# A change to a kernel

A Trainium2 kernel in raw Bass. Each change is traced through the code before it is run; then its result is given, and at the end why.

## The inputs

The reference program's inputs, by name, type and shape:

~~~text
L0_attn_a_x: float32 [32, 256, 128]
L0_attn_a_Wq: float32 [128, 128]
L0_attn_a_Wk: float32 [128, 128]
L0_attn_a_Wq2: float32 [128, 128]
L0_attn_a_Wk2: float32 [128, 128]
L0_attn_a_Wv: float32 [128, 128]
L0_attn_a_Wproj: float32 [128, 128]
L0_attn_b_W_charge: float32 [1, 128]
L0_attn_b_b_charge: float32 [1]
L0_attn_b_W_shell: float32 [64, 128]
L0_attn_b_b_shell: float32 [64]
L0_attn_b_omega: float32 [32, 64]
L0_attn_b_rff_bias: float32 [32]
L0_attn_b_W_combine: float32 [64, 320]
L0_attn_b_W_v: float32 [128, 128]
L0_attn_b_b_v: float32 [128]
L0_attn_b_W_out: float32 [128, 128]
L0_attn_b_b_out: float32 [128]
L0_attn_b_log_temp: float32 []
L0_ffn_centroids: float32 [8, 128]
L0_ffn_ln_g: float32 [128]
L0_ffn_ln_b: float32 [128]
L0_ffn_w1: float32 [8, 128, 512]
L0_ffn_b1: float32 [8, 512]
L0_ffn_w2: float32 [8, 512, 128]
L0_ffn_b2: float32 [8, 128]
~~~

## The kernel

This version passes the check below. Parts that the changes do not touch are left out, as marked.

~~~python
import math
from contextlib import ExitStack
import concourse.bass as bass
from concourse import mybir
F32 = mybir.dt.float32
BF16 = mybir.dt.bfloat16
I32 = mybir.dt.int32
U32 = mybir.dt.uint32
ALU = mybir.AluOpType
ACT = mybir.ActivationFunctionType
AX = mybir.AxisListType
P = 128
D = 128
B, T = 32, 256
TOKENS = B * T
TILES = TOKENS // P
PER = T // P
H = 16
DH = D // H
E = 8
CAP = TOKENS // E
F = 512
FC = F // P
SLOTS = CAP // P
# ... lines 25 to 28 left out
GROUP = 4
PASSES = 8
CANDS = 15
TAKEN = -1.5e38
ROUND = 1.5 * 2.0**23
TWO_PI = (6.28125, 0.0019350051879882812, 3.0199159819567e-07)
PI = 3.1415925
ROOM = 1
def wait_apart(eng, semaphore, value, passed):
    eng.wait_ge(semaphore, value)
    eng.sem_inc(passed, 1)
class Chain:
    def __init__(self, eng, sem):
        self.eng, self.sem, self.n = eng, sem, 0
# ... lines 43 to 48 left out
    def sem(name):
        used.append(nc.alloc_semaphore(name))
        return used[-1]
# ... lines 52 to 66 left out
        norm_rows = nc.dram_tensor("norm_rows", (TOKENS, D), F32, kind="Internal").ap()
        ffn_rows = nc.dram_tensor("ffn_rows", (TOKENS, D), F32, kind="Internal").ap()
# ... lines 69 to 99 left out
def statistics(nc, sem, k, tag, twice=False):
    with ExitStack() as ctx:
        def sb(name, shape, dt=F32):
            return ctx.enter_context(nc.sbuf_tensor(f"{name}_{tag}", shape, dt))
# ... lines 104 to 145 left out
        def sb(name, shape, dt=F32):
            return ctx.enter_context(nc.sbuf_tensor(f"{name}_aa", shape, dt))
        def ps(name):
            return ctx.enter_context(nc.psum_tensor(f"{name}_aa", [P, 512], F32))
# ... lines 150 to 188 left out
        passed = sem("aa_passed")
# ... lines 190 to 214 left out
                def turn(g, par, i, more):
                    if more:
                        queries(g + 1, 1 - par)
# ... lines 218 to 232 left out
                def turn(g, par, i, more):
                    for h in range(H):
                        wait_apart(pool, patt_done, H * g + h + 1, passed)
                        diag = patt[h % 4][:, :].rearrange("p (c q) -> p c q", q=P)[:, 0:3:2, :]
                        pool.affine_select(out=diag, in_=diag, pattern=[[0, 2], [1, P]], compare_op=ALU.is_ge,
                                           fill=0.0, base=0, channel_multiplier=-1).then_inc(masked, 1)
                        if more and h == 8:
                            keys(g + 1, 1 - par)
                        if more and h == 12:
                            queries(g + 1, 1 - par, (spread[par], 256 * i + 256))
# ... lines 243 to 390 left out
def normalise_for_experts(nc, sem, d, k, norm_rows, layer):
# ... lines 392 to 394 left out
    with ExitStack() as ctx:
        def sb(name, shape, dt=F32):
            return ctx.enter_context(nc.sbuf_tensor(f"{name}_{tag}", shape, dt))
        def ps(name):
            return ctx.enter_context(nc.psum_tensor(f"{name}_{tag}", [P, 512], F32))
        k = {**k, "rstd_1": sb("rstd_1", [P, TILES]), "rstd_2": sb("rstd_2", [P, TILES]), "shift_2": sb("shift_2", [P, TILES])}
        statistics(nc, sem, k, tag, twice=True)
        gain = sb("gain", [P, D])
        bias = sb("bias", [P, D])
# ... lines 404 to 408 left out
        p_t = [ps(f"p_t{i}") for i in range(2)]
# ... lines 410 to 420 left out
        rows = norm_rows.rearrange("(n p) d -> p n d", p=P)
# ... lines 422 to 425 left out
        with nc.Block() as block:
            @block.sync
            def _(sp):
# ... lines 429 to 434 left out
                sp.dma_start(bias[:], d["L0_ffn_ln_b"].rearrange("(a d) -> a d", a=1).broadcast_to([P, D])).then_inc(loaded, 16)
                sp.dma_start(cent[:], d["centroids_t"]).then_inc(loaded, 16)
                def turn(g, b, i):
                    sp.wait_ge(norm_done, g + 3)
                    sp.dma_start(rows[:, bass.ds(GROUP * g, GROUP), :], norm[b][:]).then_inc(stored[b], 16)
                plan(sp, turn)
                for counter in stored:
                    sp.wait_ge(counter, ROOM + 16 * (steps // NB))
            @block.vector
            def _(dve):
                dve.wait_ge(loaded, 48)
                def turn(g, b, i):
                    dve.wait_ge(gained_done, g + 1)
                    for j in range(GROUP):
                        n = GROUP * g + j
                        dve.tensor_scalar(raw[b % 2][:, j, :], k["x"][:, n, :], k["rstd_2"][:, bass.ds(n, 1)],
                                          k["shift_2"][:, bass.ds(n, 1)], ALU.mult, ALU.add).then_inc(raw_done, 1)
                    dve.wait_ge(raw_done, GROUP * g + GROUP)
                    dve.wait_ge(norm_done, g + 1)
                    dve.tensor_tensor(gained[b % 2][:], raw[b % 2][:], gain[:, None, :].broadcast_to([P, GROUP, D]),
                                      ALU.mult).then_inc(gained_done, 1)
                plan(dve, turn)
                dve.wait_ge(scored, steps + 2)
                dve.tensor_copy(k["scores"][:, :, :], p_sc[:, :].rearrange("p (n e) -> p e n", e=E)).then_inc(kept, 1)
            @block.gpsimd
            def _(pool):
                pool.wait_ge(loaded, 48)
                def turn(g, b, i):
                    pool.wait_ge(gained_done, g + 3)
                    pool.wait_ge(stored[b], ROOM + 16 * i)
                    pool.wait_ge(turned, g + 1)
                    pool.tensor_tensor(norm[b][:], gained[b % 2][:], bias[:, None, :].broadcast_to([P, GROUP, D]),
                                       ALU.add).then_inc(norm_done, 1)
                plan(pool, turn)
            @block.tensor
            def _(pe):
                pe.wait_ge(loaded, 48)
                def turn(g, b, i):
                    pe.wait_ge(norm_done, g + 3)
                    pe.wait_ge(copied, g + 1)
                    for j in range(GROUP):
                        mm = pe.transpose(p_t[b % 2][:, j * P:(j + 1) * P], norm[b][:, j, :], k["ident"][:])
                    mm.then_inc(turned, 1)
                    pe.wait_ge(copied, g + 3)
                    for j in range(GROUP):
                        mm = pe.matmul(p_sc[:, bass.ds((GROUP * g + j) * E, E)], norm_t[b % 2][:, j, :], cent[:],
                                       start=True, stop=True)
                    mm.then_inc(scored, 1)
                plan(pe, turn)
            @block.scalar
            def _(act):
                def turn(g, b, i):
                    act.wait_ge(raw_done, GROUP * g + GROUP)
                    for j in range(GROUP):
                        n = GROUP * g + j
                        act.activation(k["x"][:, n, :], k["x"][:, n, :], ACT.Identity, bias=k["shift"][:, bass.ds(n, 1)],
                                       scale=k["rstd_1"][:, bass.ds(n, 1)]).then_inc(x_done, 1)
                    act.wait_ge(turned, g + NB + 1)
                    act.wait_ge(scored, g + 1)
                    act.activation(norm_t[b % 2][:], p_t[b % 2][:, :].rearrange("p (j q) -> p j q", j=GROUP),
                                   ACT.Identity).then_inc(copied, 1)
# ... lines 496 to 501 stand in the diff
        def ps(name):
            return ctx.enter_context(nc.psum_tensor(f"{name}_{tag}", [P, 512], F32))
        first_cand = sb("first_cand", [P, CANDS])
        digits = sb("digits", [P, PASSES, CANDS], U32)
        weight = sb("weight", [P, PASSES])
        before = sb("before", [P, P], BF16)
        ones = sb("ones", [P, P], BF16)
        lanes = sb("lanes", [P, P], BF16)
        place = sb("place", [P, TILES, 2, SLOTS], BF16)
        eighth = sb("eighth", [P, 2, SLOTS], BF16)
        ones_f = sb("ones_f", [P, TILES])
        avail = sb("avail", [P, TILES])
        s = sb("s", [P, TILES])
        cand = sb("cand", [P, CANDS], U32)
# ... lines 516 to 539 stand in the diff
        w1 = [sb(f"w1_{i}", [P, F]) for i in range(2)]
        w2 = [sb(f"w2_{i}", [P, FC, D]) for i in range(2)]
        b1 = [sb(f"b1_{i}", [P, FC]) for i in range(2)]
        b2 = [sb(f"b2_{i}", [P, D]) for i in range(2)]
        rows = [sb(f"rows{i}", [P, SLOTS, D]) for i in range(2)]
        rows_t = sb("rows_t", [P, CAP])
        hid = sb("hid", [P, FC, CAP])
# ... lines 547 to 566 stand in the diff
        rt_done = sem(f"rows_turned_{tag}")
        rt_copied = sem(f"rows_t_copied_{tag}")
        up_done = sem(f"up_done_{tag}")
        gelu_done = sem(f"gelu_done_{tag}")
        down_done = sem(f"down_done_{tag}")
        y_copied = sem(f"y_copied_{tag}")
        y_ready = sem(f"y_ready_{tag}")
        scattered = [sem(f"scattered{i}_{tag}") for i in range(2)]
# ... lines 575 to 605 stand in the diff
                    sp.dma_start(b2[par][:], b2_src).then_inc(wl[par], 16)
                plan(sp, turn)
            @block.vector
            def _(dve):
                dve.wait_ge(consts, 16 * 7)
                dve.memset(ones[:], 1.0).then_inc(sv, 1)
# ... lines 612 to 775 stand in the diff
                    for m in range(8):
                        gelu(m)
                    copy_y(0)
                    copy_y(1)
# ... lines 780 to 808 stand in the diff
    per = TILES // steps
    with ExitStack() as ctx:
        buf = [ctx.enter_context(nc.sbuf_tensor(f"buf{i}_{tag}", [P, per, D], F32)) for i in range(4)]
        loaded = [sem(f"rows_loaded{i}_{tag}") for i in range(4)]
        added = sem(f"rows_added_{tag}")
        measured = sem(f"rows_measured_{tag}")
        stored = sem(f"out_stored_{tag}")
        rows = rows_dram.rearrange("(n p) d -> p n d", p=P)
        out_v = out.rearrange("b (t p) d -> p (b t) d", p=P) if out is not None else None
        with nc.Block() as block:
            @block.sync
            def _(sp):
                for g in range(steps):
                    if g >= 4:
                        sp.wait_ge(added, g - 3)
                    sp.dma_start(buf[g % 4][:], rows[:, g * per:(g + 1) * per, :]).then_inc(loaded[g % 4], 16)
            if out is not None:
                @block.scalar
                def _(act):
                    for g in range(steps):
                        act.wait_ge(added, g + 1)
                        act.dma_start(out_v[:, g * per:(g + 1) * per, :], k["x"][:, g * per:(g + 1) * per, :]).then_inc(stored, 16)
                    act.wait_ge(stored, 16 * steps)
            @block.vector
            def _(dve):
                for g in range(steps):
                    dve.wait_ge(loaded[g % 4], 16 * (g // 4) + 16)
                    part = k["x"][:, g * per:(g + 1) * per, :]
                    dve.tensor_tensor(part, part, buf[g % 4][:], ALU.add).then_inc(added, 1)
                    if out is None:
                        dve.wait_ge(added, g + 1)
                        for n in range(g * per, (g + 1) * per):
# ... lines 841 to 851 left out
def features(nc, d, k, sem, values, phases, powers, decay):
    W = FEAT + D
    steps = TILES // GROUP
    with ExitStack() as ctx:
        def sb(name, shape, dt=F32):
            return ctx.enter_context(nc.sbuf_tensor(f"{name}_fe", shape, dt))
        def ps(name):
            return ctx.enter_context(nc.psum_tensor(f"{name}_fe", [P, 512], F32))
# ... lines 860 to 878 left out
        p_t = [ps(f"p_t{i}") for i in range(2)]
# ... lines 880 to 1004 left out
def attend(nc, d, k, sem, values, phases, powers, decay):
    KC = 3
    with ExitStack() as ctx:
        def sb(name, shape, dt=F32):
            return ctx.enter_context(nc.sbuf_tensor(f"{name}_at", shape, dt))
        def ps(name):
            return ctx.enter_context(nc.psum_tensor(f"{name}_at", [P, 512], F32))
# ... lines 1012 to 1033 left out
        p_y = ps("p_y")
# ... lines 1035 to 1054 left out
        passed = sem("at_passed")
# ... lines 1056 to 1060 left out
        with nc.Block() as block:
# ... lines 1062 to 1090 left out
            def _(pe):
# ... lines 1092 to 1094 left out
                def turn(g, par):
# ... lines 1096 to 1115 left out
                    for c in range(3):
                        mm = pe.transpose(p_pt[:, c * P:(c + 1) * P], prob[par][:, c * P:(c + 1) * P], k["ident"][:])
# ... lines 1118 to 1125 left out
                    for t in range(PER):
                        mm = pe.matmul(p_y[:, t * D:(t + 1) * D], o_t[par][:, t * P:(t + 1) * P], w_out[:], start=True, stop=True)
# ... lines 1128 to 1147 left out
            def _(dve):
                def turn(g, par):
# ... lines 1150 to 1152 left out
                    dve.tensor_tensor_reduce(logit[par][:, P:384], p_s[par][:, P:384], decay[:], 1.0, -3.0e38,
                                             ALU.mult, ALU.max, top[par][:, 1:2]).then_inc(l_done, 1)
                    dve.wait_ge(l_done, ROOM + 2 * g + 2)
                    dve.tensor_scalar(ntop[par][:], top[par][:], -1.0, None, ALU.mult).then_inc(n_done, 1)
# ... lines 1157 to 1163 left out
                    for t in range(PER):
                        tile = bass.ds(PER * g + t, 1)
                        xs = k["x"][:, tile, :].rearrange("p a e -> p (a e)")
                        dve.scalar_tensor_tensor(xs, p_y[:, t * D:(t + 1) * D], rmass[par][:, t:t + 1], xs,
                                                 ALU.mult, ALU.add).then_inc(x_done, 1)
                    for t in range(PER):
                        dve.wait_ge(x_done, ROOM + 2 * g + t + 1)
                        tile = bass.ds(PER * g + t, 1)
# ... lines 1172 to 1174 left out
def _layouts(i):
    import numpy as np
    def rope_pair(w):
        t = np.asarray(w).T
        half = np.arange(D).reshape(H, 2, DH // 2)[:, ::-1, :].reshape(D)
        return np.stack([t, t[:, half]], 0)
# ... lines 1181 to 1199 left out
def _constants():
    import numpy as np
    bfloat16 = mybir.dt.np(BF16)
    c = {"c_ident": np.eye(P, dtype=np.float32)}
    inv = 1.0 / 10000.0 ** (np.arange(0, DH, 2, dtype=np.float32) / np.float32(DH))
    freqs = np.outer(np.arange(T, dtype=np.float32), inv.astype(np.float32)).astype(np.float32)
    cos, sin = np.cos(freqs).astype(np.float32).T, np.sin(freqs).astype(np.float32).T
    c["c_rope"] = np.stack([np.tile(np.concatenate([cos, cos]), (H, 1)),
                            np.tile(np.concatenate([sin, -sin]), (H, 1))], 1)
    keys = (np.arange(1, CANDS + 1, dtype=np.uint64) << 28).astype(np.uint32)
    bits = np.where(keys >> 31, keys ^ np.uint32(1 << 31), ~keys)
    c["c_first_cand"] = np.tile(bits.view(np.float32), (P, 1))
    shifts = 28 - 4 * np.arange(PASSES)
    dig = np.stack([(np.arange(1, CANDS + 1, dtype=np.uint64) << int(s)).astype(np.uint32) for s in shifts])
# ... lines 1214 to 1220 stand in the diff
    place[:, :, 1, :] = p[:, None, None]
    c["c_place"] = place.astype(bfloat16)
    c["c_eighth"] = np.tile(np.arange(SLOTS).astype(bfloat16), (P, 2, 1))
    q, m = np.arange(P)[:, None], np.arange(T)[None, :]
    c["c_decay"] = np.exp(np.float32(-0.3) * np.abs(q + P - m).astype(np.float32) / np.float32(10.0)).astype(np.float32)
    c["c_bar"] = np.where(p[:, None] < p[None, :], -1e30, 0.0).astype(bfloat16)
    c["c_ident_b"] = np.eye(P).astype(bfloat16)
    scale = math.sqrt(2.0 / (2 * RFF)) * math.sqrt(math.exp(-0.5))
# ... lines 1229 to 1249 left out
~~~

## The check

Each version is built for the chip and then run in the instruction-level simulator with its race detector on. The run must end, and the outputs must be finite and agree with the reference within bounds. A version can fail by a data race, a semaphore race, a deadlock, NaN or inf, wrong values, a read of memory that it has not written, or a refusal by the build. The simulator fills memory that was never written with NaN and refuses most reads of bytes that still belong to an earlier tile.

## Change 1, to the kernel above

~~~diff
--- before.py
+++ after.py
@@ -496,6 +496,8 @@
                 plan(act, turn)
 def experts(nc, sem, d, k, norm_rows, ffn_rows, layer):
     tag = f"e{layer}"
+    CHUNKS = 8
+    per = TILES // CHUNKS
     with ExitStack() as ctx:
         def sb(name, shape, dt=F32):
             return ctx.enter_context(nc.sbuf_tensor(f"{name}_{tag}", shape, dt))
@@ -516,24 +518,27 @@
         reach = sb("reach", [P, TILES, CANDS], BF16)
         count = sb("count", [P, CANDS])
         passed = sb("passed", [P, CANDS])
-        found_f = sb("found_f", [P, 1])
         found = sb("found", [P, 1], U32)
         prefix = sb("prefix", [P, 1], U32)
         flip = sb("flip", [P, 1], U32)
         above = sb("above", [P, TILES], BF16)
         equal = sb("equal", [P, TILES], BF16)
         total = sb("total", [P, TILES])
+        sure = sb("sure", [P, 1])
         need = sb("need", [P, 1])
         rank = sb("rank", [P, TILES])
         within = sb("within", [P, TILES])
-        chosen = sb("chosen", [P, TILES], BF16)
+        chosen = [sb(f"chosen{i}", [P, TILES], BF16) for i in range(2)]
+        upto = sb("upto", [P, TILES])
+        order = sb("order", [P, TILES])
         slot = sb("slot", [P, TILES])
         slot_i = sb("slot_i", [P, TILES], I32)
         low = sb("low", [P, TILES], I32)
         high = sb("high", [P, TILES], I32)
-        low_f = sb("low_f", [P, TILES])
-        high_f = sb("high_f", [P, TILES])
+        low_b = sb("low_b", [P, TILES], BF16)
+        high_b = sb("high_b", [P, TILES], BF16)
         lane_of = sb("lane_of", [P, TILES, P], BF16)
+        tile_is = sb("tile_is", [P, TILES, 2 * SLOTS], BF16)
         tile_of = sb("tile_of", [P, TILES, 2, SLOTS], BF16)
         tok_hi = sb("tok_hi", [P, SLOTS])
         index = [sb(f"index{i}", [P, SLOTS], U32) for i in range(2)]
@@ -547,20 +552,26 @@
         y = sb("y", [P, SLOTS, D])
         yb = [sb(f"yb{i}", [P, SLOTS, D]) for i in range(2)]
         p_cnt = ps("p_cnt")
-        p_pre = ps("p_pre")
-        p_tot = ps("p_tot")
-        p_idx = ps("p_idx")
+        p_rank = ps("p_rank")
+        p_list = ps("p_list")
         p_t = ps("p_t")
         p_h = [ps(f"p_h{i}") for i in range(2)]
-        p_y = ps("p_y")
+        p_y = [ps(f"p_y{i}") for i in range(2)]
+        p_idx = p_list[:, 2 * TILES:2 * TILES + 2 * SLOTS]
         consts = sem(f"consts_{tag}")
         wl = [sem(f"expert_loaded{i}_{tag}") for i in range(2)]
         reached = sem(f"reached_{tag}")
         counted = sem(f"counted_{tag}")
         sv = sem(f"search_step_{tag}")
+        lv = sem(f"list_step_{tag}")
+        prefixed = sem(f"prefixed_{tag}")
         marked = sem(f"marked_{tag}")
         ranked = sem(f"ranked_{tag}")
-        onehot = sem(f"onehot_{tag}")
+        chosen_done = sem(f"chosen_{tag}")
+        chosen_ranked = sem(f"chosen_ranked_{tag}")
+        slots_done = sem(f"slots_done_{tag}")
+        lanes_done = sem(f"lanes_done_{tag}")
+        tiles_done = sem(f"tiles_done_{tag}")
         listed = sem(f"listed_{tag}")
         index_done = sem(f"index_done_{tag}")
         gathered = [sem(f"gathered{i}_{tag}") for i in range(2)]
@@ -575,31 +586,38 @@
         scatters_seen = sem(f"scatters_seen_{tag}")
         wait_passed = sem(f"passed_{tag}")
         def plan(eng, turn):
-            turn(0, 0, 0, search=True, compute=False)
-            with eng.Fori(0, (E - 2) // 2) as i:
-                turn(2 * i + 1, 1, i, search=True, compute=True)
-                turn(2 * i + 2, 0, i + 1, search=True, compute=True)
-            turn(E - 1, 1, E // 2 - 1, search=False, compute=True)
-            turn(E, 0, E // 2, search=None, compute=True)
-        LINKS = 1 + 6 * PASSES + 2 - 1 + 1 + 6 + 14
+            for e in range(3):
+                turn(e, e % 2, e // 2)
+            with eng.Fori(0, (E - 4) // 2) as i:
+                turn(2 * i + 3, 1, i + 1)
+                turn(2 * i + 4, 0, i + 2)
+            for e in range(E - 1, E + 2):
+                turn(e, e % 2, e // 2)
+        def does(e):
+            if not isinstance(e, int):
+                return True, (e - 1,), True
+            lists = () if e == 0 or e > E - 1 else (e - 1,) if e < E - 1 else (e - 1, e)
+            return e < E - 1, lists, e >= 2
+        MARK_LINKS = 1 + 4 * PASSES + 3 + 1
+        SEARCH_LINKS = MARK_LINKS + 6
+        PREFIXES = PASSES - 2
+        LIST_LINKS = 8
         with nc.Block() as block:
             @block.sync
             def _(sp):
-                for counter in (y_ready, scatters_seen, rt_copied, y_copied, up_done, down_done, rt_done):
-                    sp.sem_inc(counter, ROOM)
                 for dst, src in ((first_cand, "c_first_cand"), (digits, "c_digits"), (weight, "c_weight"),
                                  (before, "c_before"), (lanes, "c_lanes"), (place, "c_place"), (eighth, "c_eighth")):
                     sp.dma_start(dst[:], d[src]).then_inc(consts, 16)
-                def turn(e, par, i, search, compute):
-                    if search is None:
+                def turn(e, par, half):
+                    if isinstance(e, int) and e >= E:
                         return
                     at = bass.ds(e, 1) if not isinstance(e, int) else slice(e, e + 1)
                     w1_src = d["L0_ffn_w1"][at, :, :].rearrange("a p f -> (a p) f")
                     w2_src = d["L0_ffn_w2"][at, :, :].rearrange("a (p c) n -> (a p) c n", c=FC)
                     b1_src = d["L0_ffn_b1"][at, :].rearrange("a (p c) -> (a p) c", c=FC)
                     b2_src = d["L0_ffn_b2"][at, :].broadcast_to([P, D])
-                    if not isinstance(e, int) or e > 0:
-                        sp.wait_ge(y_ready, ROOM + e - 1)
+                    if not isinstance(e, int) or e > 1:
+                        sp.wait_ge(y_ready, e - 1)
                     sp.dma_start(w1[par][:], w1_src).then_inc(wl[par], 16)
                     sp.dma_start(w2[par][:], w2_src).then_inc(wl[par], 16)
                     sp.dma_start(b1[par][:], b1_src).then_inc(wl[par], 16)
@@ -612,164 +630,221 @@
                 dve.memset(ones_f[:], 1.0).then_inc(sv, 1)
                 dve.memset(avail[:], -TAKEN).then_inc(sv, 1)
                 dve.wait_ge(sv, 3)
-                def turn(e, par, i, search, compute):
-                    if search is None:
-                        return
-                    base = 3 + LINKS * e
+                def listing(l, par):
+                    done = [0]
+                    def link(ins):
+                        done[0] += 1
+                        ins.then_inc(lv, 1)
+                        dve.wait_ge(lv, LIST_LINKS * l + done[0])
+                    def slots():
+                        dve.wait_ge(chosen_ranked, l + 1)
+                        link(dve.tensor_tensor_scan(upto[:], ones_f[:], p_list[:, TILES:2 * TILES], 0.0, ALU.mult, ALU.add))
+                        link(dve.tensor_tensor(order[:], upto[:], p_list[:, 0:TILES], ALU.add))
+                        link(dve.scalar_tensor_tensor(slot[:], order[:], 1.0, chosen[par][:], ALU.add, ALU.mult))
+                    def parts():
+                        link(dve.tensor_scalar(slot_i[:], slot[:], -1.0, None, ALU.add))
+                        dve.tensor_scalar(low[:], slot_i[:], P - 1, None, ALU.bitwise_and).then_inc(lv, 1)
+                        done[0] += 1
+                        link(dve.tensor_scalar(high[:], slot_i[:], 7, None, ALU.arith_shift_right))
+                    def narrow():
+                        dve.tensor_copy(low_b[:], low[:]).then_inc(lv, 1)
+                        done[0] += 1
+                        link(dve.tensor_copy(high_b[:], high[:]))
+                        if not isinstance(l, int) or l > 0:
+                            dve.wait_ge(tiles_done, l)
+                        dve.tensor_tensor(tile_is[:], high_b[:, :, None].broadcast_to([P, TILES, 2 * SLOTS]),
+                                          eighth[:].rearrange("p a b -> p (a b)")[:, None, :].broadcast_to([P, TILES, 2 * SLOTS]),
+                                          ALU.is_equal).then_inc(slots_done, 1)
+                    def lane_chunk(c):
+                        if c == 0 and (not isinstance(l, int) or l > 0):
+                            dve.wait_ge(listed, l)
+                        part = slice(c * per, (c + 1) * per)
+                        dve.tensor_tensor(lane_of[:, part, :], low_b[:, part, None].broadcast_to([P, per, P]),
+                                          lanes[:, None, :].broadcast_to([P, per, P]), ALU.is_equal).then_inc(lanes_done, 1)
+                    def result():
+                        dve.wait_ge(listed, l + 1)
+                        if not isinstance(l, int) or l > 1:
+                            dve.wait_ge(scatters_seen, l - 1)
+                        dve.tensor_scalar(tok_hi[:], p_idx[:, 0:SLOTS], float(P), None, ALU.mult).then_inc(index_done, 1)
+                        dve.wait_ge(index_done, 2 * l + 1)
+                        dve.tensor_tensor(index[par][:], tok_hi[:], p_idx[:, SLOTS:2 * SLOTS], ALU.add).then_inc(index_done, 1)
+                        assert done[0] == LIST_LINKS, done
+                    return slots, parts, narrow, lane_chunk, result
+                def turn(e, par, half):
+                    seek, lists, _ = does(e)
                     done = [0]
                     def link(ins):
                         done[0] += 1
                         ins.then_inc(sv, 1)
-                        dve.wait_ge(sv, base + done[0])
+                        dve.wait_ge(sv, 3 + SEARCH_LINKS * e + done[0])
+                    if isinstance(e, int) and e >= E:
+                        return
                     at = bass.ds(e, 1) if not isinstance(e, int) else slice(e, e + 1)
-                    if search:
-                        link(dve.tensor_tensor(s[:], k["scores"][:, at, :].rearrange("p a n -> p (a n)"), avail[:], ALU.min))
-                        for n in range(PASSES):
-                            c = (first_cand[:] if n == 0 else cand[:].bitcast(F32))[:, None, :].broadcast_to([P, TILES, CANDS])
-                            dve.tensor_tensor(reach[:], s[:, :, None].broadcast_to([P, TILES, CANDS]), c,
-                                              ALU.is_ge).then_inc(reached, 1)
-                            dve.wait_ge(counted, PASSES * e + n + 1)
-                            link(dve.tensor_reduce(count[:], p_cnt[:, 0:8 * CANDS].rearrange("p (n c) -> p c n", c=CANDS), AX.X, ALU.add))
-                            link(dve.tensor_scalar(passed[:], count[:], float(CAP), weight[:, n:n + 1], ALU.is_ge, ALU.mult))
-                            link(dve.tensor_reduce(found_f[:], passed[:], AX.X, ALU.add))
-                            link(dve.tensor_copy(found[:], found_f[:]))
-                            if n == 0:
-                                link(dve.tensor_scalar(flip[:].bitcast(I32), found[:].bitcast(I32), -1, 31, ALU.bitwise_xor, ALU.arith_shift_right))
-                                link(dve.tensor_scalar(flip[:].bitcast(I32), flip[:].bitcast(I32), -2**31, None, ALU.bitwise_or))
-                                link(dve.tensor_tensor(prefix[:], found[:], flip[:], ALU.bitwise_xor))
-                            else:
-                                link(dve.tensor_tensor(prefix[:], prefix[:], found[:], ALU.bitwise_xor))
-                            if n + 1 < PASSES:
-                                link(dve.tensor_scalar(cand[:], digits[:, n + 1, :], prefix[:, 0:1], None, ALU.bitwise_xor))
-                        limit = prefix[:].bitcast(F32)
-                        link(dve.tensor_scalar(above[:], s[:], limit, None, ALU.is_gt))
-                        dve.tensor_scalar(equal[:], s[:], limit, None, ALU.is_equal).then_inc(marked, 1)
-                        dve.wait_ge(ranked, 2 * e + 1)
-                        link(dve.tensor_reduce(need[:], p_idx[:, 0:TILES], AX.X, ALU.add))
-                        link(dve.tensor_scalar(need[:], need[:], -1.0, float(CAP), ALU.mult, ALU.add))
-                        link(dve.tensor_tensor_scan(total[:], ones_f[:], p_tot[:, 0:TILES], 0.0, ALU.mult, ALU.add))
-                        link(dve.tensor_tensor(rank[:], total[:], p_tot[:, 0:TILES], ALU.subtract))
-                        link(dve.tensor_tensor(rank[:], rank[:], p_pre[:, 0:TILES], ALU.add))
-                        link(dve.scalar_tensor_tensor(within[:], rank[:], need[:, 0:1], equal[:], ALU.is_lt, ALU.mult))
-                        dve.tensor_tensor(chosen[:], within[:], above[:], ALU.add).then_inc(marked, 1)
-                    else:
-                        dve.tensor_scalar(chosen[:], avail[:], 0.0, None, ALU.is_gt).then_inc(marked, 1)
-                    dve.wait_ge(ranked, 2 * e + 2 if search else 2 * E - 1)
-                    link(dve.tensor_tensor_scan(total[:], ones_f[:], p_tot[:, 0:TILES], 0.0, ALU.mult, ALU.add))
-                    link(dve.tensor_tensor(rank[:], total[:], p_tot[:, 0:TILES], ALU.subtract))
-                    link(dve.tensor_tensor(rank[:], rank[:], p_pre[:, 0:TILES], ALU.add))
-                    link(dve.scalar_tensor_tensor(slot[:], rank[:], 1.0, chosen[:], ALU.add, ALU.mult))
-                    link(dve.tensor_scalar(slot_i[:], slot[:], -1.0, None, ALU.add))
-                    link(dve.tensor_scalar(low[:], slot_i[:], P - 1, None, ALU.bitwise_and))
-                    link(dve.tensor_scalar(high[:], slot_i[:], 7, None, ALU.arith_shift_right))
-                    link(dve.tensor_copy(low_f[:], low[:]))
-                    link(dve.tensor_copy(high_f[:], high[:]))
-                    link(dve.tensor_tensor(lane_of[:], low_f[:, :, None].broadcast_to([P, TILES, P]),
-                                           lanes[:, None, :].broadcast_to([P, TILES, P]), ALU.is_equal))
-                    link(dve.tensor_tensor(tile_of[:].rearrange("p n a b -> p n (a b)"), high_f[:, :, None].broadcast_to([P, TILES, 2 * SLOTS]),
-                                           eighth[:].rearrange("p a b -> p (a b)")[:, None, :].broadcast_to([P, TILES, 2 * SLOTS]), ALU.is_equal))
-                    dve.tensor_tensor(tile_of[:], tile_of[:], place[:], ALU.mult).then_inc(onehot, 1)
-                    link(dve.tensor_scalar(slot[:], chosen[:], 2 * TAKEN, -TAKEN, ALU.mult, ALU.add))
-                    link(dve.tensor_tensor(avail[:], avail[:], slot[:], ALU.min))
-                    dve.wait_ge(listed, e + 1)
-                    if not isinstance(e, int) or e > 0:
-                        dve.wait_ge(scatters_seen, ROOM + e - 1)
-                    link(dve.tensor_scalar(tok_hi[:], p_idx[:, 0:SLOTS], float(P), None, ALU.mult))
-                    dve.tensor_tensor(index[par][:], tok_hi[:], p_idx[:, SLOTS:2 * SLOTS], ALU.add).then_inc(index_done, 1)
-                    assert not search or done[0] == LINKS, done
+                    if not seek:
+                        dve.tensor_scalar(chosen[par][:], avail[:], 0.0, None, ALU.is_gt).then_inc(chosen_done, 1)
+                        for l in lists:
+                            slots, parts, narrow, lane_chunk, result = listing(l, l % 2)
+                            slots(), parts(), narrow()
+                            for c in range(CHUNKS):
+                                lane_chunk(c)
+                            result()
+                        return
+                    windows = [[] for _ in range(PASSES)]
+                    if lists:
+                        slots, parts, narrow, lane_chunk, result = listing(lists[0], 1 - par)
+                        chunks = [lambda c=c: lane_chunk(c) for c in range(CHUNKS)]
+                        windows = [[slots], [parts, narrow], chunks[0:2], chunks[2:4], chunks[4:6], chunks[6:8], [], [result]]
+                    link(dve.tensor_tensor(s[:], k["scores"][:, at, :].rearrange("p a n -> p (a n)"), avail[:], ALU.min))
+                    for n in range(PASSES):
+                        c = (first_cand[:] if n == 0 else cand[:].bitcast(F32))[:, None, :].broadcast_to([P, TILES, CANDS])
+                        dve.tensor_tensor(reach[:], s[:, :, None].broadcast_to([P, TILES, CANDS]), c,
+                                          ALU.is_ge).then_inc(reached, 1)
+                        for piece in windows[n]:
+                            piece()
+                        dve.wait_ge(counted, PASSES * e + n + 1)
+                        link(dve.tensor_reduce(count[:], p_cnt[:, 0:8 * CANDS].rearrange("p (n c) -> p c n", c=CANDS), AX.X, ALU.add))
+                        link(dve.tensor_scalar(passed[:], count[:], float(CAP), weight[:, n:n + 1], ALU.is_ge, ALU.mult))
+                        with nc.allow_low_precision(reason="a digit times its weight is exact in both"):
+                            link(dve.tensor_reduce(found[:], passed[:], AX.X, ALU.add))
+                        if n == 0:
+                            link(dve.tensor_scalar(flip[:].bitcast(I32), found[:].bitcast(I32), -1, 31, ALU.bitwise_xor, ALU.arith_shift_right))
+                            link(dve.tensor_scalar(flip[:].bitcast(I32), flip[:].bitcast(I32), -2**31, None, ALU.bitwise_or))
+                            link(dve.tensor_tensor(prefix[:], found[:], flip[:], ALU.bitwise_xor))
+                            link(dve.tensor_scalar(cand[:], digits[:, 1, :], prefix[:, 0:1], None, ALU.bitwise_xor))
+                        elif n + 1 < PASSES:
+                            link(dve.tensor_scalar(cand[:], digits[:, n + 1, :], prefix[:, 0:1], found[:, 0:1],
+                                                   ALU.bitwise_xor, ALU.bitwise_xor))
+                            dve.tensor_tensor(prefix[:], prefix[:], found[:], ALU.bitwise_xor).then_inc(prefixed, 1)
+                            dve.wait_ge(prefixed, PREFIXES * e + n)
+                        else:
+                            link(dve.tensor_tensor(prefix[:], prefix[:], found[:], ALU.bitwise_xor))
+                    limit = prefix[:].bitcast(F32)
+                    dve.tensor_scalar(equal[:], s[:], limit, None, ALU.is_equal).then_inc(marked, 1)
+                    link(dve.tensor_scalar(above[:], s[:], limit, None, ALU.is_gt))
+                    dve.wait_ge(ranked, e + 1)
+                    link(dve.tensor_reduce(sure[:], p_rank[:, 2 * TILES:3 * TILES], AX.X, ALU.add))
+                    link(dve.tensor_scalar(need[:], sure[:], -1.0, float(CAP), ALU.mult, ALU.add))
+                    link(dve.tensor_tensor_scan(total[:], ones_f[:], p_rank[:, TILES:2 * TILES], 0.0, ALU.mult, ALU.add))
+                    link(dve.tensor_tensor(rank[:], total[:], p_rank[:, 0:TILES], ALU.add))
+                    link(dve.scalar_tensor_tensor(within[:], rank[:], need[:, 0:1], equal[:], ALU.is_lt, ALU.mult))
+                    dve.tensor_tensor(chosen[par][:], within[:], above[:], ALU.add).then_inc(chosen_done, 1)
+                    dve.wait_ge(chosen_done, e + 1)
+                    link(dve.scalar_tensor_tensor(avail[:], chosen[par][:], 2 * TAKEN, avail[:], ALU.mult, ALU.add))
+                    assert done[0] == SEARCH_LINKS, done
                 plan(dve, turn)
             @block.tensor
             def _(pe):
                 pe.wait_ge(consts, 16 * 7)
                 pe.wait_ge(sv, 3)
-                def turn(e, par, i, search, compute):
-                    o = 1 - par
-                    oi = i if par == 1 else i - 1
-                    c = e - 1
-                    def turn_rows(half):
-                        if half == 0:
-                            pe.wait_ge(gathered[o], 16 * SLOTS * (oi + 1))
-                            pe.wait_ge(wl[o], 64 * (oi + 1))
-                        pe.wait_ge(rt_copied, ROOM + 2 * c + half)
+                def turn(e, par, half):
+                    seek, lists, compute = does(e)
+                    c = e - 2
+                    def turn_rows(h):
+                        if h == 0:
+                            pe.wait_ge(gathered[par], 16 * SLOTS * half)
+                            pe.wait_ge(wl[par], 64 * half)
+                        if not isinstance(e, int) or c > 0 or h > 0:
+                            pe.wait_ge(rt_copied, 2 * c + h)
                         for j in range(4):
-                            mm = pe.transpose(p_t[:, j * P:(j + 1) * P], rows[o][:, 4 * half + j, :], k["ident"][:])
+                            mm = pe.transpose(p_t[:, j * P:(j + 1) * P], rows[par][:, 4 * h + j, :], k["ident"][:])
                         mm.then_inc(rt_done, 1)
                     def up(m):
-                        f, half = m % FC, m // FC
-                        pe.wait_ge(rt_copied, ROOM + 2 * c + half + 1)
+                        f, h = m % FC, m // FC
+                        pe.wait_ge(rt_copied, 2 * c + h + 1)
                         if m >= 2:
                             pe.wait_ge(gelu_done, 8 * c + m - 1)
-                        pe.matmul(p_h[m % 2][:], w1[o][:, f:F:FC], rows_t[:, half * 512:(half + 1) * 512],
+                        pe.matmul(p_h[m % 2][:], w1[par][:, f:F:FC], rows_t[:, h * 512:(h + 1) * 512],
                                   start=True, stop=True).then_inc(up_done, 1)
                     def down(t):
                         pe.wait_ge(gelu_done, 8 * c + (4 if t < 4 else 8))
-                        if t % 4 == 0:
-                            pe.wait_ge(y_copied, ROOM + 2 * c + t // 4)
+                        if t % 4 == 0 and (not isinstance(e, int) or c > 0):
+                            pe.wait_ge(y_copied, 2 * c - 1 + t // 4)
                         for f in range(FC):
-                            mm = pe.matmul(p_y[:, (t % 4) * D:(t % 4 + 1) * D], hid[:, f, t * P:(t + 1) * P], w2[o][:, f, :],
+                            mm = pe.matmul(p_y[t // 4][:, (t % 4) * D:(t % 4 + 1) * D], hid[:, f, t * P:(t + 1) * P], w2[par][:, f, :],
                                            start=(f == 0), stop=(f == FC - 1))
                         if t % 4 == 3:
                             mm.then_inc(down_done, 1)
-                    def ranks(marks, value):
-                        pe.wait_ge(marked, value)
-                        pe.matmul(p_pre[:, 0:TILES], before[:], marks[:], start=True, stop=True)
-                        return pe.matmul(p_tot[:, 0:TILES], ones[:], marks[:], start=True, stop=True)
-                    def choose():
-                        if search:
-                            ranks(equal, 2 * e + 1)
-                            pe.matmul(p_idx[:, 0:TILES], ones[:], above[:], start=True, stop=True).then_inc(ranked, 1)
-                            ranks(chosen, 2 * e + 2).then_inc(ranked, 1)
-                        else:
-                            ranks(chosen, 2 * E - 1).then_inc(ranked, 1)
-                        pe.wait_ge(onehot, e + 1)
-                        for n in range(TILES):
-                            mm = pe.matmul(p_idx[:, 0:2 * SLOTS], lane_of[:, n, :], tile_of[:, n, :, :].rearrange("p a b -> p (a b)"),
-                                           start=(n == 0), stop=(n == TILES - 1))
-                        mm.then_inc(listed, 1)
-                    pieces = [[], [lambda: turn_rows(0)], [lambda: turn_rows(1), lambda: up(0), lambda: up(1)],
-                              [lambda: up(2), lambda: up(3)], [lambda: up(4), lambda: up(5)],
-                              [lambda: up(6), lambda: up(7), lambda: down(0)],
-                              [lambda: down(1), lambda: down(2), lambda: down(3)],
-                              [lambda: down(4), lambda: down(5), lambda: down(6), lambda: down(7)]]
-                    if search is False:
-                        choose()
+                    def list_chunk(l, n):
+                        pe.wait_ge(lanes_done, CHUNKS * l + n + 1)
+                        if n == 0:
+                            pe.wait_ge(tiles_done, l + 1)
+                        for t in range(n * per, (n + 1) * per):
+                            mm = pe.matmul(p_idx, lane_of[:, t, :], tile_of[:, t, :, :].rearrange("p a b -> p (a b)"),
+                                           start=(t == 0), stop=(t == TILES - 1))
+                        if n == CHUNKS - 1:
+                            mm.then_inc(listed, 1)
+                    def rank_chosen(l, lpar):
+                        pe.wait_ge(chosen_done, l + 1)
+                        if not isinstance(l, int) or l > 0:
+                            pe.wait_ge(index_done, 2 * l)
+                        pe.matmul(p_list[:, 0:TILES], before[:], chosen[lpar][:], start=True, stop=True)
+                        pe.matmul(p_list[:, TILES:2 * TILES], ones[:], chosen[lpar][:], start=True, stop=True).then_inc(chosen_ranked, 1)
+                    pieces = [[] for _ in range(PASSES + 2)]
+                    if compute:
+                        pieces = [[lambda: turn_rows(0)], [lambda: turn_rows(1), lambda: up(0)],
+                                  [lambda: up(1), lambda: up(2)], [lambda: up(3), lambda: up(4)],
+                                  [lambda: up(5), lambda: up(6)], [lambda: up(7), lambda: down(0)],
+                                  [lambda: down(1), lambda: down(2)], [lambda: down(3), lambda: down(4)],
+                                  [lambda: down(5)], [lambda: down(6), lambda: down(7)]]
+                    if not seek:
+                        for l in lists:
+                            if l == E - 1:
+                                rank_chosen(l, l % 2)
+                            for n in range(CHUNKS):
+                                list_chunk(l, n)
+                        for piece in sum(pieces, []):
+                            piece()
+                        return
+                    if lists:
+                        l = lists[0]
+                        for n in range(2, 6):
+                            pieces[n + 1] = [lambda n=n: list_chunk(l, 2 * n - 4), lambda n=n: list_chunk(l, 2 * n - 3)] + pieces[n + 1]
                     for n in range(PASSES):
-                        if search:
-                            pe.wait_ge(reached, PASSES * e + n + 1)
-                            for q in range(8):
-                                mm = pe.matmul(p_cnt[:, 0:8 * CANDS], ones[:],
-                                               reach[:, q * 8:(q + 1) * 8, :].rearrange("p n c -> p (n c)"),
-                                               start=(q == 0), stop=(q == 7))
-                            mm.then_inc(counted, 1)
-                        if compute:
-                            for piece in pieces[n]:
-                                piece()
-                    if search:
-                        choose()
+                        pe.wait_ge(reached, PASSES * e + n + 1)
+                        for q in range(8):
+                            mm = pe.matmul(p_cnt[:, 0:8 * CANDS], ones[:],
+                                           reach[:, q * 8:(q + 1) * 8, :].rearrange("p n c -> p (n c)"),
+                                           start=(q == 0), stop=(q == 7))
+                        mm.then_inc(counted, 1)
+                        for piece in pieces[n]:
+                            piece()
+                    pe.wait_ge(marked, e + 1)
+                    pe.matmul(p_rank[:, 0:TILES], before[:], equal[:], start=True, stop=True)
+                    pe.matmul(p_rank[:, TILES:2 * TILES], ones[:], equal[:], start=True, stop=True)
+                    pe.wait_ge(sv, 3 + SEARCH_LINKS * e + MARK_LINKS)
+                    pe.matmul(p_rank[:, 2 * TILES:3 * TILES], ones[:], above[:], start=True, stop=True).then_inc(ranked, 1)
+                    for piece in pieces[PASSES]:
+                        piece()
+                    rank_chosen(e, par)
+                    for piece in pieces[PASSES + 1]:
+                        piece()
                 plan(pe, turn)
             @block.scalar
             def _(act):
-                def turn(e, par, i, search, compute):
+                def turn(e, par, half):
+                    _, _, compute = does(e)
                     if not compute:
                         return
-                    o = 1 - par
-                    oi = i if par == 1 else i - 1
-                    c = e - 1
-                    def copy_rows(half):
-                        act.wait_ge(rt_done, ROOM + 2 * c + half + 1)
-                        act.wait_ge(up_done, ROOM + 8 * c)
-                        act.activation(rows_t[:, half * 512:(half + 1) * 512], p_t[:], ACT.Identity).then_inc(rt_copied, 1)
+                    c = e - 2
+                    later = not isinstance(e, int) or c > 0
+                    def copy_rows(h):
+                        act.wait_ge(rt_done, 2 * c + h + 1)
+                        if later:
+                            act.wait_ge(up_done, 8 * c)
+                        act.activation(rows_t[:, h * 512:(h + 1) * 512], p_t[:], ACT.Identity).then_inc(rt_copied, 1)
                     def gelu(m):
-                        f, half = m % FC, m // FC
-                        act.wait_ge(up_done, ROOM + 8 * c + m + 1)
-                        act.wait_ge(down_done, ROOM + 2 * c)
-                        act.wait_ge(wl[o], 64 * (oi + 1))
-                        act.activation(hid[:, f, half * 512:(half + 1) * 512], p_h[m % 2][:], ACT.Gelu_apprx_tanh,
-                                       bias=b1[o][:, f:f + 1]).then_inc(gelu_done, 1)
-                    def copy_y(half):
-                        act.wait_ge(down_done, ROOM + 2 * c + half + 1)
-                        act.wait_ge(y_ready, ROOM + c)
-                        act.activation(y[:, 4 * half:4 * half + 4, :], p_y[:, :].rearrange("p (t n) -> p t n", n=D),
+                        f, h = m % FC, m // FC
+                        act.wait_ge(up_done, 8 * c + m + 1)
+                        if later:
+                            act.wait_ge(down_done, 2 * c)
+                        act.wait_ge(wl[par], 64 * half)
+                        act.activation(hid[:, f, h * 512:(h + 1) * 512], p_h[m % 2][:], ACT.Gelu_apprx_tanh,
+                                       bias=b1[par][:, f:f + 1]).then_inc(gelu_done, 1)
+                    def copy_y(h):
+                        act.wait_ge(down_done, 2 * c + h + 1)
+                        if later:
+                            act.wait_ge(y_ready, c)
+                        act.activation(y[:, 4 * h:4 * h + 4, :], p_y[h][:, :].rearrange("p (t n) -> p t n", n=D),
                                        ACT.Identity).then_inc(y_copied, 1)
                     copy_rows(0)
                     copy_rows(1)
@@ -780,29 +855,36 @@
                 plan(act, turn)
             @block.gpsimd
             def _(pool):
-                def turn(e, par, i, search, compute):
+                pool.wait_ge(consts, 16 * 7)
+                def turn(e, par, half):
+                    _, lists, compute = does(e)
+                    for l in lists:
+                        lpar = 1 - par if not isinstance(l, int) else l % 2
+                        pool.wait_ge(slots_done, l + 1)
+                        if not isinstance(l, int) or l > 0:
+                            pool.wait_ge(listed, l)
+                        pool.tensor_tensor(tile_of[:].rearrange("p n a b -> p n (a b)"), tile_is[:],
+                                           place[:].rearrange("p n a b -> p n (a b)"), ALU.mult).then_inc(tiles_done, 1)
+                        if not isinstance(l, int) or l > 1:
+                            pool.wait_ge(scattered[lpar], 16 * SLOTS * ((half if lpar == par else half + par - 1)))
+                            pool.sem_inc(scatters_seen, 1)
+                            pool.wait_ge(rt_done, 2 * l - 2)
+                        wait_apart(pool, index_done, 2 * l + 2, wait_passed)
+                        for j in range(SLOTS):
+                            pool.indirect_dma_start(rows[lpar][:, j, :], None, norm_rows,
+                                                    bass.IndirectOffsetOnAxis(ap=index[lpar][:, j:j + 1], axis=0)).then_inc(gathered[lpar], 16)
                     if compute:
-                        o = 1 - par
-                        oi = i if par == 1 else i - 1
-                        c = e - 1
-                        pool.wait_ge(y_copied, ROOM + 2 * c + 2)
-                        pool.wait_ge(wl[o], 64 * (oi + 1))
-                        pool.tensor_tensor(yb[o][:], y[:], b2[o][:, None, :].broadcast_to([P, SLOTS, D]), ALU.add).then_inc(y_ready, 1)
-                        wait_apart(pool, y_ready, ROOM + c + 1, wait_passed)
+                        c = e - 2
+                        pool.wait_ge(y_copied, 2 * c + 2)
+                        pool.wait_ge(wl[par], 64 * half)
+                        pool.tensor_tensor(yb[par][:], y[:], b2[par][:, None, :].broadcast_to([P, SLOTS, D]), ALU.add).then_inc(y_ready, 1)
+                        wait_apart(pool, y_ready, c + 1, wait_passed)
                         for j in range(SLOTS):
-                            pool.indirect_dma_start(ffn_rows, bass.IndirectOffsetOnAxis(ap=index[o][:, j:j + 1], axis=0),
-                                                    yb[o][:, j, :], None).then_inc(scattered[o], 16)
-                    if search is not None:
-                        if compute:
-                            pool.wait_ge(rt_done, ROOM + 2 * e - 2)
-                        wait_apart(pool, index_done, e + 1, wait_passed)
-                        for j in range(SLOTS):
-                            pool.indirect_dma_start(rows[par][:, j, :], None, norm_rows,
-                                                    bass.IndirectOffsetOnAxis(ap=index[par][:, j:j + 1], axis=0)).then_inc(gathered[par], 16)
-                    if compute:
-                        pool.wait_ge(scattered[o], 16 * SLOTS * (oi + 1))
-                        pool.sem_inc(scatters_seen, 1)
+                            pool.indirect_dma_start(ffn_rows, bass.IndirectOffsetOnAxis(ap=index[par][:, j:j + 1], axis=0),
+                                                    yb[par][:, j, :], None).then_inc(scattered[par], 16)
                 plan(pool, turn)
+                for par in range(2):
+                    pool.wait_ge(scattered[par], 16 * SLOTS * (E // 2))
 def add_rows(nc, sem, k, rows_dram, out, layer):
     tag = f"r{layer}"
     steps = 8
@@ -1214,7 +1296,7 @@
     c["c_digits"] = np.tile(dig, (P, 1, 1))
     c["c_weight"] = np.tile((2.0 ** shifts).astype(np.float32), (P, 1))
     p = np.arange(P)
-    c["c_before"] = (p[:, None] < p[None, :]).astype(bfloat16)
+    c["c_before"] = ((p[:, None] < p[None, :]) - 1.0).astype(bfloat16)
     c["c_lanes"] = np.tile(p.astype(bfloat16), (P, 1))
     place = np.zeros((P, TILES, 2, SLOTS), np.float32)
     place[:, :, 0, :] = np.arange(TILES)[None, :, None]
~~~

### Trace

1. Hunks in order.
   - `CHUNKS = 8`, `per = 8` are added to `experts`.
   - SBUF: `found_f`, `low_f`, `high_f` go; `sure`, `upto`, `order`, `low_b`, `high_b`, `tile_is` and a doubled `chosen` come.
   - PSUM: `p_rank`, `p_list` (with `p_idx` inside it) and two `p_y` replace `p_pre`, `p_tot`, `p_idx`, `p_y`. New semaphores: `lv`, `prefixed`, `chosen_done`, `chosen_ranked`, `slots_done`, `lanes_done`, `tiles_done`.
   - `plan` runs e = 0..2, a loop over 3..6, then 7..9. Listing of l runs at turn l+1, except that turn 7 lists 6 and 7. Compute of c runs at turn c+2.
   - SP loses the ROOM increments. DVE, PE, ACT and Pool turns are rewritten around `does`. Final scatter waits are added.
   - `c_before` has 1 subtracted.

2. PSUM space: `p_cnt`, `p_rank`, `p_list`, `p_t`, two `p_h` and two `p_y` are 8 tensors of [P, 512] fp32, one bank each. The Trainium skill's PSUM page gives 8 banks per partition, so they fit. In `p_list`, columns 0..127 hold ranks and `p_idx` takes 128..143. SBUF growth is about 2.4 KiB, most of it `tile_is` (64·16·2 = 2048 bytes).

3. Are the link counts right? Search: 1 for `s`; pass 0 has count, passed, found, flip, flip, prefix, cand = 7; passes 1..6 have 4 each = 24; pass 7 has 4. That is 36, and `above` makes 37. `MARK_LINKS` = 1+32+3+1 = 37. Then sure, need, total, rank, within, avail are 6, matching `SEARCH_LINKS`. `prefixed` gets 6 per expert, equal to `PREFIXES`. Listing has 3 + 3 + 2 = 8 = `LIST_LINKS`. All agree.

4. Is the new arithmetic right? `before` is now [p<q]−1, so each rank column holds the prefix minus the column's total. `total` is the inclusive scan, and their sum is the exclusive rank as before. The values 0 and −1 are exact in bf16. The `avail` update is chosen·2·TAKEN + avail: chosen entries go to about −1.5e38 from +1.5e38, and the others stay. The last expert takes `avail > 0`. No overflow: 3e38 is below the fp32 maximum.

5. Operand legality: `order` reads `upto` in SBUF and `p_list` in PSUM, one PSUM input. `index` reads `tok_hi` and `p_idx`, also one. The `cand` op has two pointer scalars, `prefix` and `found`, both U32, as the Trainium skill's vector page requires. The reduction into `found` is wrapped in `allow_low_precision`. Pool's `tile_of` multiply reads SBUF only.

6. Does `p_list` get overwritten too soon? `rank_chosen(l)` waits `index_done >= 2*l`, which is both results of l−1. DVE reads the ranks in `slots` after `chosen_ranked >= l+1`, and PE's `p_idx` matmuls wait on `lanes_done`, issued after those links were waited for. The accumulation over t = 0..63 is finished by `listed` before the next rank matmul sets `start`. No bank conflict shows.

7. First trips. Turn 0: search 0 only. Turn 1: search 1, list 0; Pool gathers 0 after `index_done >= 2`. Turn 2: search 2, list 1, compute 0. PE waits `gathered[0] >= 128*1`, supplied in turn 1, and `wl[0] >= 64`. Pool ends the turn with eight scatters of expert 0, so `scattered[0]` reaches 128. SP's turn 2 load waits `y_ready >= 1`, which follows.

8. Middle trip, e = 3 (par 1, half 1), l = 2, lpar 0: Pool waits `scattered[0] >= 128*(1+1-1)` = 128, met by expert 0 at turn 2. It then raises `scatters_seen` to 1, as DVE's `result` needs (l−1 = 1). `rt_done >= 2` needs expert 0 turned. Turn e = 4 (par 0, half 2), l = 3, lpar 1: `scattered[1] >= 128*(2+0-1)` = 128, expert 1 at turn 3. Turns 5 and 6 ask 256 of `scattered[0]` and 256 of `scattered[1]`, supplied by experts 2 and 3 at turns 4 and 5. These close.

9. Within a seek turn, could DVE and PE block each other? DVE issues lanes 0,1 in window 2 and PE uses them in `pieces[3]`; lanes 6,7 in window 5 against `pieces[6]`; `result` stands in window 7, after `reached` for pass 7 was posted. Each PE wait is on something DVE posted in an earlier window. `tile_of` comes from Pool at the start of its turn, after `slots_done`. No cycle.

10. Last list, turn 7 (`does(7)`: not seek, lists (6, 7), compute true), par 1, half = 7//2 = 3. For l = 6, lpar 0, Pool waits `scattered[0] >= 128*(3+1-1)` = 384: experts 0, 2, 4 scattered at turns 2, 4, 6. Met. `scatters_seen` becomes 5, and `result` for l = 6 asks 5.

11. For l = 7, lpar = 1 = par, so the branch `half if lpar == par` gives `pool.wait_ge(scattered[1], 16 * SLOTS * 3)` = 384. Who supplies it? `scattered[1]` is raised by experts 1, 3, 5, computed at turns 3, 5, 7, with 8·16 = 128 each. Before turn 7's compute it holds at most 256.

12. Can the third 128 come from elsewhere? Expert 5's scatters are in `if compute:` of this same Pool turn, written after the `for l in lists` loop. Pool's queue reaches them only past the wait of step 11. The printed Pool block is the only one that increments `scattered`. The threshold itself names the right event, since `index[1]` and `yb[1]` belong to expert 5, but the wait stands in front of its own producer on one queue.

13. Consequences: PE completes `list_chunk(7, ...)`, because `tiles_done` was posted before the wait, and may run expert 5's matmuls; ACT can reach `y_copied >= 12`. DVE stops in `result` for l = 7 at `scatters_seen >= 6`, whose sixth increment follows Pool's stuck wait. PE and ACT then stall at expert 6, which needs expert 5's `y_ready`. No engine frees Pool.

14. Remaining places: `chosen[par]` rewritten at e is last read by listing e−2 in turn e−1, on DVE, after `chosen_ranked`. `tile_is` is guarded by `tiles_done`, `tile_of` and `lane_of` by `listed`, and `p_y` by `y_copied >= 2*c - 1 + t//4`. `rows[1]` for l = 7 waits `rt_done >= 12`, which PE can supply. None of these fails earlier on the printed lines.

15. Weighing: counts, banks, operands and the six earlier listing waits close. The single fault is certain on every schedule: at turn 7 Pool waits for 384 on `scattered[1]` with 256 available and the remaining 128 behind it. The forecast is a hang there.

Verdict before the run: it deadlocks (chance of passing: 3 in 100).

### Result

The version deadlocked.

~~~text
DeadlockException: Deadlock detected!
simulate(): machine quiescent with 8 timeline(s) still parked — deadlock:
  Core 0: PL waits for an instruction of its own.
  The program has branches, so an instruction said to be still to come may never run.
  Core 0: PL is stuck at I-6310 (EventSemaphore, just before kernel.py:874): scattered1_e0 (Sem127) is 256 and must be >= 384. PL I-6345 (DMACopy, kernel.py:883) would add 16, but comes 22 instructions after this wait, on the same engine; 15 more instructions would add to it.
  Core 0: DVE is stuck at I-4262 (TensorScalarPtr, kernel.py:668): scatters_seen_e0 (Sem128) is 5 and must be >= 6. PL I-6310 (EventSemaphore, just before kernel.py:874) would add 1, but PL is stuck at it.
  Core 0: SP is stuck at I-3188 (DMACopy, kernel.py:621): y_ready_e0 (Sem125) is 5 and must be >= 6. PL I-6340 (TensorTensor, kernel.py:880) would add 1, but comes 19 instructions after I-6310, where PL is stuck; 2 more instructions would add to it.
  Core 0: PE is stuck at I-5623 (EventSemaphore, just before kernel.py:749): gathered1_e0 (Sem118) is 384 and must be >= 512. PL I-6316 (DMACopy, kernel.py:874) would add 16, but comes 3 instructions after I-6310, where PL is stuck; 7 more instructions would add to it.
  Core 0: ACT is stuck at I-5972 (Activation, kernel.py:847): y_ready_e0 (Sem125) is 5 and must be >= 6. PL I-6340 (TensorTensor, kernel.py:880) would add 1, but comes 19 instructions after I-6310, where PL is stuck; 2 more instructions would ad
~~~

## Trying a fix

Steps 10 to 13 found this fault. PL's stop is the l = 7 wait: `scattered1_e0` is 256 of 384, the missing 128 being expert 5's eight scatters later in that Pool turn. DVE, SP, PE and ACT only follow. The message is cut in ACT's line.

~~~diff
--- before.py
+++ after.py
@@ -859,11 +859,5 @@
                 def turn(e, par, half):
                     _, lists, compute = does(e)
-                    for l in lists:
-                        lpar = 1 - par if not isinstance(l, int) else l % 2
-                        pool.wait_ge(slots_done, l + 1)
-                        if not isinstance(l, int) or l > 0:
-                            pool.wait_ge(listed, l)
-                        pool.tensor_tensor(tile_of[:].rearrange("p n a b -> p n (a b)"), tile_is[:],
-                                           place[:].rearrange("p n a b -> p n (a b)"), ALU.mult).then_inc(tiles_done, 1)
+                    def gather(l, lpar):
                         if not isinstance(l, int) or l > 1:
                             pool.wait_ge(scattered[lpar], 16 * SLOTS * ((half if lpar == par else half + par - 1)))
@@ -874,4 +868,13 @@
                             pool.indirect_dma_start(rows[lpar][:, j, :], None, norm_rows,
                                                     bass.IndirectOffsetOnAxis(ap=index[lpar][:, j:j + 1], axis=0)).then_inc(gathered[lpar], 16)
+                    for l in lists:
+                        lpar = 1 - par if not isinstance(l, int) else l % 2
+                        pool.wait_ge(slots_done, l + 1)
+                        if not isinstance(l, int) or l > 0:
+                            pool.wait_ge(listed, l)
+                        pool.tensor_tensor(tile_of[:].rearrange("p n a b -> p n (a b)"), tile_is[:],
+                                           place[:].rearrange("p n a b -> p n (a b)"), ALU.mult).then_inc(tiles_done, 1)
+                        if not isinstance(l, int) or l < E - 1:
+                            gather(l, lpar)
                     if compute:
                         c = e - 2
@@ -883,4 +886,6 @@
                             pool.indirect_dma_start(ffn_rows, bass.IndirectOffsetOnAxis(ap=index[par][:, j:j + 1], axis=0),
                                                     yb[par][:, j, :], None).then_inc(scattered[par], 16)
+                    if isinstance(e, int) and e == E - 1:
+                        gather(e, par)
                 plan(pool, turn)
                 for par in range(2):
~~~

Pool still posts `tiles_done` for l = 7 before computing, so PE can finish `list_chunk(7, 7)` and reach expert 5. Expert 5's scatters then bring `scattered[1]` to 384, the sixth `scatters_seen` releases DVE, and the l = 7 gather precedes turn 9. The threshold, the `rt_done >= 12` guard and all totals stay. Expert 6's gather stays ahead of the compute. The remaining risk is a race or wrong value that the hang hid; a pass is likelier. Chance of passing: 80 in 100.

The patched version passed the check.

The run confirms that the hang is gone and that the race or wrong value that the forecast feared does not show; the patched version was not run on a chip. The patch cures the fault: only list 7's `gather` moves behind expert 5's scatters, the order that reusing `index[1]` needs.

## Why change 1 failed

An engine cannot pass a wait whose only producer is later in its own stream. The rule comes from the code and the message. The Trainium skill describes an instruction stream per engine and a strict FIFO queue for Pool, so a chip would hang as well (not run).

Before the change, each Pool turn with a compute part issued the scatters first and ended with the wait on `scattered[o]`, so every such wait stood behind its producer.

The trace in hindsight. The forecast was right. Steps 11 and 12 decided it, and the patched version, which leaves the threshold alone and moves the wait behind its producer, passed.

Step 13 is wrong on PE: "PE and ACT then stall at expert 6". PE is parked on `gathered[1]` at 384 of 512, expert 7's rows in turn 9; expert 6's `down` needed only `gelu_done` and `y_copied` 11 and 12, which ACT could supply. ACT does stop at expert 6.

Step 15 is wrong: "six earlier listing waits". The scatter wait exists only for l > 1, so five precede it, l = 2 to 6, matching `scatters_seen` 5.

Step 9 is wrong: "Each PE wait is on something DVE posted". PE also waits on `gathered`, `wl`, `tiles_done`, `rt_copied`, `gelu_done` and `y_copied`, from the DMAs, Pool and ACT.

To carry over. When a pipelined loop's tail turn does the work of two turns, recompute each wait threshold in that turn and check that no increment it needs stands behind the wait in the waiting engine's own stream, or depends on work that does.
